# A change to a kernel

A Trainium2 kernel in raw Bass. Each change is traced through the code before it is run; then its result is given, and at the end why.

## The inputs

From the reference program:

~~~python
kernel_name = 'mk_vit_tower_d1_tok_img768_r4_f3a22c'
~~~

The reference program's inputs, by name, type and shape:

~~~text
x: float32 [8, 3, 96, 96]
L0_tok_w: float32 [192, 3, 8, 8]
L0_tok_b: float32 [192]
L0_attn_W_in: float32 [192, 902]
L0_attn_conv_w: float32 [512, 4]
L0_attn_conv_b: float32 [512]
L0_attn_dt_bias: float32 [6]
L0_attn_A_log: float32 [6]
L0_attn_D: float32 [6]
L0_attn_norm_w: float32 [384]
L0_attn_W_out: float32 [384, 192]
L0_ffn_ln1_w: float32 [192]
L0_ffn_ln1_b: float32 [192]
L0_ffn_ln2_w: float32 [192]
L0_ffn_ln2_b: float32 [192]
L0_ffn_attn_qkv_w: float32 [192, 576]
L0_ffn_attn_qkv_b: float32 [576]
L0_ffn_attn_proj_w: float32 [192, 192]
L0_ffn_attn_proj_b: float32 [192]
L0_ffn_w_g: float32 [192, 8]
L0_ffn_exp_fc_w: float32 [8, 192, 768]
L0_ffn_exp_fc_b: float32 [8, 1, 768]
L0_ffn_exp_proj_w: float32 [8, 768, 192]
L0_ffn_exp_proj_b: float32 [8, 1, 192]
~~~

## The kernel

This version passes the check below. Parts that the changes do not touch are left out, as marked.

~~~python
from contextlib import ExitStack
import concourse.bass as bass
from concourse import mybir
ALU = mybir.AluOpType
ACT = mybir.ActivationFunctionType
F32 = mybir.dt.float32
BF16 = mybir.dt.bfloat16
I32 = mybir.dt.int32
AX = mybir.AxisListType
IMAGES = 8
CHANNELS, SIDE, PATCH = 3, 96, 8
GRID = SIDE // PATCH
TOKENS = GRID * GRID
T = TOKENS // 2
TILES = 2 * IMAGES
D = 192
HALF = D // 2
# ... lines 18 to 22 left out
TAPS = 4
D_PROJ = 2 * D_INNER + 2 * STATE + HEADS
AHEADS, AHEAD = 12, 16
PAD = 32
GROUPS = AHEADS // 4
EXPERTS = 8
CAP = 360
CHUNK = CAP // 3
FF = 4 * D
FT = FF // 128
ROW = D + EXPERTS + 1
# ... lines 34 to 40 left out
def tower(nc, a, out):
    with ExitStack() as ctx:
        def sb(name, shape, dt=F32):
            return ctx.enter_context(nc.sbuf_tensor(name, shape, dt))
        def over(arena, at, shape, dt=F32):
# ... lines 46 to 49 left out
            end = at + (size if dt == F32 else size // 2)
            view = arena[0:shape[0], at:end]
# ... lines 52 to 54 left out
        def sem(name):
            return ctx.enter_context(nc.semaphore(name))
        xslots = nc.dram_tensor("xslots", [SLOTS, ROW], F32, kind="Internal").ap()
        ysum = nc.dram_tensor("ysum", [NTOK + CAP, D], F32, kind="Internal").ap()
        ps = ctx.enter_context(nc.psum_tensor("ps", [128, 8, 512], F32))
        arena_p = sb("arena_p", [128, 2 * GROUPS * 12 * T])
        xin, n = over(arena_p, 0, [HALF, 2, NTOK])
        rnd = arena_p[0:HALF, n:2 * n]
        probs, n = over(arena_p, 0, [T, GROUPS, 4, 3, T])
        probsT, _ = over(arena_p, n, [T, GROUPS, 4, 3, T])
# ... lines 65 to 77 left out
        xd, _ = over(arena_q, 0, [T, TILES, ROW])
        ident = sb("ident", [128, 128])
        identb = sb("identb", [128, 128], BF16)
        r_le_t = sb("r_le_t", [T, T], BF16)
        r_gt_s = sb("r_gt_s", [T, T], BF16)
# ... lines 83 to 88 stand in the diff
        revw = sb("revw", [T, TILES, EXPERTS])
        restart = sb("restart", [T, EXPERTS * 2 * TILES])
        win = sb("win", [HALF, 2, D_PROJ])
        cw = sb("cw", [128, NCH, TAPS])
        cb = sb("cb", [128, NCH])
# ... lines 94 to 98 left out
        ln1w = sb("ln1w", [HALF, 2])
        ln1b = sb("ln1b", [HALF, 2])
        ln2w = sb("ln2w", [T, D])
        ln2b = sb("ln2b", [T, D])
        wqkv = sb("wqkv", [HALF, 2, 3 * D])
# ... lines 104 to 110 stand in the diff
        fcb = sb("fcb", [128, EXPERTS * FT])
        pjb = sb("pjb", [CHUNK, EXPERTS * D])
        win_tok = sb("win_tok", [HALF, 2, D])
        rndw = sb("rndw", [HALF, 2 * D])
        wqT = sb("wqT", [HALF, 2, D], BF16)
# ... lines 116 to 152 left out
        yg = sb("yg", [128, 3, TOKENS])
        ysq = sb("ysq", [128, 3, TOKENS])
        msq = sb("msq", [T, 2])
        rms = sb("rms", [T, 2])
        xh = sb("xh", [T, 2, 2, D])
# ... lines 158 to 168 stand in the diff
        x2T = sb("x2T", [HALF, 2, TOKENS])
        base = sb("base", [T, 2, D])
        lg = sb("lg", [T, TILES, EXPERTS])
        top = sb("top", [T, 2, TILES])
        cand = sb("cand", [T, TILES, EXPERTS])
# ... lines 174 to 179 left out
        before = sb("before", [T, EXPERTS, 2 * TILES])
# ... lines 181 to 192 left out
        fill = sb("fill", [CHUNK, 3, ROW])
# ... lines 194 to 199 left out
        s_part = sem("s_part")
# ... lines 201 to 253 left out
        s_h1 = sem("s_h1")
        s_conv_step = sem("s_conv_step")
        s_y_step = sem("s_y_step")
        s_var1 = sem("s_var1")
        s_rstd1 = sem("s_rstd1")
# ... lines 259 to 267 stand in the diff
        s_pT = sem("s_pT")
# ... lines 269 to 276 stand in the diff
        s_based = sem("s_based")
        s_var2 = sem("s_var2")
        s_rstd2 = sem("s_rstd2")
        s_x2 = sem("s_x2")
        s_xd = sem("s_xd")
        s_x2T = sem("s_x2T")
        s_x2Te = sem("s_x2Te")
        s_lgp = sem("s_lgp")
        s_lg = sem("s_lg")
        s_ln_step = sem("s_ln_step")
        s_max_step = sem("s_max_step")
        s_x1_step = sem("s_x1_step")
        s_ao_step = sem("s_ao_step")
# ... lines 290 to 314 left out
        def bc(ap, n):
            return ap.unsqueeze(len(ap.shape)).to_broadcast(list(ap.shape) + [n])
        def bc_at(ap, at, n):
            v = ap.unsqueeze(at)
            s = list(v.shape)
            s[at] = n
            return v.to_broadcast(s)
        def imgs(t, i):
            return t[:, bass.ds(i * 2, 2), :]
        def tile(t, i, j):
            return t[:, bass.ds(i * 2 + j, 1), :].rearrange("t o d -> t (o d)")
        def run_slots(eng, slot):
            slot(0, 0, True, False)
            with eng.Fori(1, IMAGES - 2, 2) as i:
# ... lines 329 to 331 left out
        class Chain:
            def __init__(self, eng, s, i, per):
                self.eng, self.s, self.i, self.per, self.n = eng, s, i, per, 0
            def __call__(self, ins):
                self.n += 1
                ins.then_inc(self.s, 1)
                self.eng.wait_ge(self.s, self.i * self.per + self.n)
# ... lines 339 to 345 stand in the diff
                sp.dma_start(dst, src).then_inc(s, 16)
            for c in range(2):
                load(xin[:, c, 0:NTOK // 2], a["patches"][c * HALF:(c + 1) * HALF, 0:NTOK // 2], s_x)
            load(win[:], a["L0_attn_W_in"].rearrange("(c p) n -> p c n", p=HALF), s_par)
            load(cw[:], a["L0_attn_conv_w"].rearrange("(c p) k -> p c k", p=128), s_par)
            load(cb[:], a["conv_b"], s_par)
            load(dskip[:], a["d_skip"], s_par)
            load(normw[:], a["norm_w"], s_par)
            load(wout[:], a["L0_attn_W_out"].rearrange("(c p) n -> p c n", p=128), s_par)
            load(wqkv[:], a["L0_ffn_attn_qkv_w"].rearrange("(c p) n -> p c n", p=HALF), s_part)
            sp.wait_ge(s_const, 1)
            load(ysum[NTOK:NTOK + CAP, :].rearrange("(c p) d -> p c d", p=CHUNK), fill[:, :, 0:D], s_based)
# ... lines 358 to 367 stand in the diff
            def load_weights(e, p):
                load(fcw[:, p, :, :], a["L0_ffn_exp_fc_w"][e].rearrange("(c p) f -> p c f", p=HALF), s_ew[p])
                load(pjw[:, p, :, :], a["L0_ffn_exp_proj_w"][e].rearrange("(f p) d -> p f d", p=128), s_ew[p])
            with sp.Fori(0, IMAGES - 1, 2) as i:
                for p in range(2):
                    sp.wait_ge(s_xc, i + p + 1)
                    load(cT[:, :], xc[STATE:128, p, NCH - 1, :], s_cT)
            sp.wait_ge(s_wo, IMAGES)
            load_weights(0, 0)
            load_weights(1, 1)
            with sp.Fori(0, IMAGES - 1, 2) as i:
                for p in range(2):
                    sp.wait_ge(s_base, i + p + 1)
                    load(ysum[bass.ds((i + p) * TOKENS, TOKENS), :].rearrange("(j t) d -> t j d", t=T), base[:], s_based)
            def load_rows(e, p):
                load(xs[:, p, :, :], xslots[bass.ds(e * CAP, CAP), :].rearrange("(c p) n -> p c n", p=CHUNK), s_ex[p])
# ... lines 384 to 386 left out
            with sp.Fori(0, EXPERTS - 3, 2) as e:
                for p in range(2):
# ... lines 389 to 391 left out
                    load(fcw[:, p, :, :], fw, s_ew[p])
                    load(pjw[:, p, :, :], pw, s_ew[p])
# ... lines 394 to 396 left out
            load(out.rearrange("b t d -> (b t) d"), ysum[0:NTOK, :], s_out)
            sp.wait_ge(s_out, 16)
        @block.scalar
        def _(act):
            def load(dst, src, s):
                act.dma_start(dst, src).then_inc(s, 16)
            act_f = nc.scalar.activation
            for c in range(2):
                load(xin[:, c, NTOK // 2:], a["patches"][c * HALF:(c + 1) * HALF, NTOK // 2:], s_x)
            load(win_tok[:], a["patch_w"].rearrange("(c p) d -> p c d", p=HALF), s_w)
            for dst, name in ((tokb, "L0_tok_b"), (dtb, "L0_attn_dt_bias"), (alog, "L0_attn_A_log"),
                              (ln2w, "L0_ffn_ln2_w"), (ln2b, "L0_ffn_ln2_b"), (projb, "L0_ffn_attn_proj_b")):
                load(dst[:], a[name].rearrange("(o d) -> o d", o=1).to_broadcast(list(dst.shape)), s_w)
            act.wait_ge(s_w, 16 * 7)
            act_f(aexp[:], alog[:], ACT.Exp).then_inc(s_aexp, 1)
            act.wait_ge(s_rnd, 1)
            act_f(wqT[:].rearrange("p c k -> p (c k)"), rndw[:], ACT.Copy, bias=-MAGIC)
            act_f(xqT[:].rearrange("p c t -> p (c t)"), rnd, ACT.Copy, bias=-MAGIC).then_inc(s_q, 1)
            for b in range(IMAGES):
                act.wait_ge(s_hnT, b + 1)
                act_f(hnT[:, :, b * TOKENS:(b + 1) * TOKENS],
                      ps[0:HALF, b % 2, 0:2 * TOKENS].rearrange("k (c t) -> k c t", c=2), ACT.Copy).then_inc(s_hnTe, 1)
            act.wait_ge(s_dtT, 1)
            act_f(dtT[:].rearrange("h (n t) -> h n t", n=3), ps[0:HEADS, 2:5, 0:NTOK // 3], ACT.Copy).then_inc(s_dtTe, 1)
            act.wait_ge(s_dabs, 1)
            act_f(dexp[:], dabs[:], ACT.Exp, scale=-1.0).then_inc(s_dexp, 1)
            act.wait_ge(s_donep, 1)
            act_f(dlog[:], donep[:], ACT.Ln).then_inc(s_dlog, 1)
            def square(m):
                act.wait_ge(s_yg, m + 1)
                act_f(ysq[:], yg[:], ACT.Square).then_inc(s_ysq, 1)
            def ssm_slot(i, p, first, last):
                act.wait_ge(s_proj, i * 3 + 2)
                act.wait_ge(s_conv, i)
                act_f(xpad[:, 0:3, TAPS - 1:], ps[:, 1, 0:3 * TOKENS].rearrange("k (c t) -> k c t", c=3), ACT.Copy)
                act_f(xpad[:, 3, TAPS - 1:], ps[:, 2, 0:TOKENS], ACT.Copy).then_inc(s_xpad, 1)
                act.wait_ge(s_seg, i + 1)
                act.wait_ge(s_mix, i)
                act_f(decay[:].rearrange("s k h t -> s k (h t)"), ps[0:T, 5:8, 0:HEADS * T], ACT.Exp).then_inc(s_decay, 1)
                if not first:
                    square(i - 1)
                act.wait_ge(s_proj, i * 3 + 3)
                act_f(sz[:, p, :, :].rearrange("k c t -> k (c t)"), ps[:, 0, 0:3 * TOKENS], ACT.Silu).then_inc(s_z, 1)
                act.wait_ge(s_conv, i + 1)
                act_f(xc[:, p, :, :], conv[:], ACT.Silu).then_inc(s_xc, 1)
# ... lines 442 to 472 stand in the diff
                for f in range(FT):
                    if f == 0:
                        act.wait_ge(s_pj, e)
                    act.wait_ge(s_fc, e * FT + (f + 1))
                    act_f(hid[:, f, :], ps[:, 2 + (2 * p + f) % 4, 0:CAP], ACT.Gelu,
                          bias=fcb[:, bass.ds(e * FT + f, 1)]).then_inc(s_gelu, 1)
            run_slots(act, exp_slot)
        @block.gpsimd
        def _(pool):
            g = nc.gpsimd
            g.memset(ident[:], 0.0)
            g.memset(identb[:], 0.0)
# ... lines 485 to 488 left out
            g.memset(maskneg[:], 0.0)
            g.memset(restart[:], 1.0)
            g.memset(fill[:], 0.0)
            g.memset(onesb[:], 1.0)
            g.memset(onecol[:], 1.0)
            g.memset(minus_half[:], -0.5)
# ... lines 495 to 505 stand in the diff
                            pattern=[[-1, T]], channel_multiplier=1)
            g.affine_select(out=r_lt_t[:], in_=r_lt_t[:], compare_op=ALU.is_gt, fill=0.0, base=0,
                            pattern=[[1, T]], channel_multiplier=-1)
            g.affine_select(out=causal[:, 0:3:2, :], in_=causal[:, 0:3:2, :], compare_op=ALU.is_ge, fill=0.0,
                            base=0, pattern=[[0, 2], [1, T]], channel_multiplier=-1)
            g.affine_select(out=maskneg[:, 0:3:2, :], in_=maskneg[:, 0:3:2, :], compare_op=ALU.is_ge, fill=-1e30,
                            base=0, pattern=[[0, 2], [-1, T]], channel_multiplier=1)
            g.affine_select(out=restart[:], in_=restart[:], compare_op=ALU.not_equal, fill=0.0,
                            base=0, pattern=[[0, EXPERTS], [1, 2 * TILES]], channel_multiplier=0)
            for e in range(EXPERTS):
                g.memset(revw[:, :, e], float(EXPERTS - e))
            g.iota(fill[:, :, TOKCOL].bitcast(I32), pattern=[[CHUNK, 3]], base=NTOK, channel_multiplier=1
                   ).then_inc(s_const, 1)
            pool.wait_ge(s_const, 1)
            for e in range(EXPERTS):
                pool.dma_start(xslots[e * CAP:(e + 1) * CAP, :].rearrange("(c p) n -> p c n", p=CHUNK), fill[:]
# ... lines 522 to 527 left out
            pool.wait_ge(s_par, 16 * NPAR)
            g.tensor_tensor(wout[:], wout[:], bc(normw[:], D), ALU.mult)
            pool.wait_ge(s_part, 16 * NPART)
            scale = float(AHEAD) ** -0.5
            for k in range(2):
                for c in range(2):
                    src = wqkv[:, c, k * D:(k + 1) * D].rearrange("p (h d) -> p h d", d=AHEAD)
                    g.tensor_scalar(wqk[:, c, k, :, 0:AHEAD], src, 1.0 if k else scale, None, ALU.mult)
            g.tensor_scalar(qkb[:, 0, :], qkb[:, 0, :], scale, None, ALU.mult).then_inc(s_prep, 1)
# ... lines 537 to 540 left out
            def ssm_slot(i, p, first, last):
                pool.wait_ge(s_seg, i)
                for k in range(3):
                    ins = g.tensor_tensor(amask[:, k], bc_at(bc_at(r_le_t[:], 1, HEADS), 1, 2),
                                          bc(asplit[:, k, bass.ds(i * 2, 2), :], T), ALU.mult)
                ins.then_inc(s_amask, 1)
                if not first:
                    pow_rms(i - 1)
            run_slots(pool, ssm_slot)
            pow_rms(IMAGES - 1)
            def rstd_ln(i):
                for n in range(2):
                    pool.wait_ge(s_var1, i * 2 + (n + 1))
                    g.tensor_tensor(rstd[:], veps[:], minus_half[:, 0:2], ALU.pow).then_inc(s_rstd1, 1)
            def after_attention(m):
                pool.wait_ge(s_x1, m + 1)
                pool.wait_ge(s_based, (m + 1) * 16)
                g.tensor_tensor(base[:], x1[:], imgs(h, m), ALU.add).then_inc(s_base, 1)
                pool.wait_ge(s_var2, m + 1)
                g.tensor_tensor(rstd[:], veps[:], minus_half[:, 0:2], ALU.pow).then_inc(s_rstd2, 1)
                pool.wait_ge(s_x2, m + 1)
                g.tensor_copy(xd[:, bass.ds(m * 2, 2), 0:D], x2[:]).then_inc(s_xd, 1)
# ... lines 563 to 572 stand in the diff
            pool.wait_ge(s_slot, 1)
            pool.wait_ge(s_xd, IMAGES)
            pool.wait_ge(s_tokcol, 1)
            pool.wait_ge(s_fillx, 16 * EXPERTS)
# ... lines 577 to 581 left out
            pool.wait_ge(s_based, 16 * (IMAGES + 1))
            def exp_slot(e, p, first, last):
# ... lines 584 to 586 left out
                g.tensor_tensor(sparep[:], onecol[0:1, :], onecol[0:1, :], ALU.mult).then_inc(s_relay, 1)
                for c in range(3):
                    g.indirect_dma_start(out=ysum[:, :],
                                         out_offset=bass.IndirectOffsetOnAxis(
                                             ap=xs[:, p, c, TOKCOL:TOKCOL + 1].bitcast(I32), axis=0),
                                         in_=og[:, p, c, :], in_offset=None, compute_op=ALU.add).then_inc(s_add, 16)
            run_slots(pool, exp_slot)
        @block.vector
        def _(dve):
            v = nc.vector
            dve.wait_ge(s_x, 16 * 4)
            v.tensor_reduce(absmax[0:HALF, 0:1], xin.rearrange("x c t -> x (c t)"), AX.X, ALU.max,
                            apply_absolute_value=True).then_inc(s_absmax, 1)
            dve.wait_ge(s_w, 16 * 7)
            v.tensor_reduce(absmax[0:HALF, 1:2], win_tok[:].rearrange("p j k -> p (j k)"), AX.X, ALU.max,
                            apply_absolute_value=True).then_inc(s_absmax, 1)
            dve.wait_ge(s_absall, 1)
            link = Chain(dve, s_a0, 0, 99)
            link(v.tensor_scalar(scales[0:HALF, :], absall[0:HALF, :], 1e-8, 1.0 / QMAX, ALU.max, ALU.mult))
            v.tensor_tensor(sxw[0:HALF, :], scales[0:HALF, 0:1], scales[0:HALF, 1:2], ALU.mult)
            link(v.reciprocal(inv[0:HALF, :], scales[0:HALF, :]))
# ... lines 608 to 623 left out
            dve.wait_ge(s_h, IMAGES)
# ... lines 625 to 631 left out
            for j in range(TILES):
                v.tensor_scalar(hn[:, j, :], h[:, j, :], mv_all[:, j, 0:1], rstd_all[:, j:j + 1],
                                ALU.subtract, ALU.mult).then_inc(s_hn, 1)
# ... lines 635 to 656 left out
            dve.wait_ge(s_par, 16 * NPAR)
            dve.wait_ge(s_const, 1)
            def gate_y(m, q):
                step = Chain(dve, s_y_step, m, 1)
# ... lines 661 to 665 left out
                v.tensor_tensor(yg[:], yg[:], sz[:, q], ALU.mult).then_inc(s_yg, 1)
            def residual(m):
                dve.wait_ge(s_wo, m + 1)
                v.tensor_scalar(msq[:], ps[0:T, 4, 400:402], 1.0 / D_INNER, EPS, ALU.mult, ALU.add).then_inc(s_msq, 1)
                dve.wait_ge(s_rms, m + 1)
                for j in range(2):
                    ins = v.scalar_tensor_tensor(out=tile(h, m, j), in0=ps[0:T, 4, j * D:(j + 1) * D],
                                                 scalar=rms[:, j:j + 1], in1=tile(h, m, j), op0=ALU.mult, op1=ALU.add)
                ins.then_inc(s_h1, 1)
            def ssm_slot(i, p, first, last):
                step = Chain(dve, s_conv_step, i, TAPS - 1)
                dve.wait_ge(s_xpad, i + 1)
                dve.wait_ge(s_xc, i)
                for k in range(TAPS):
                    for c in range(NCH):
                        if k == 0:
                            ins = v.tensor_scalar(conv[:, c, :], xpad[:, c, 0:TOKENS], cw[:, c, 0:1], cb[:, c:c + 1],
                                                  ALU.mult, ALU.add)
                        else:
                            ins = v.scalar_tensor_tensor(out=conv[:, c, :], in0=xpad[:, c, k:k + TOKENS],
                                                         scalar=cw[:, c, k:k + 1], in1=conv[:, c, :],
                                                         op0=ALU.mult, op1=ALU.add)
                    if k < TAPS - 1:
                        step(ins)
                step.close()
                ins.then_inc(s_conv, 1)
                if not first:
# ... lines 693 to 695 left out
                for j in range(2):
                    ins = v.tensor_tensor(dtx[:, p, j], ps[0:T, j, 0:D_INNER].rearrange("t (h d) -> t h d", h=HEADS),
                                          bc(tile(dt, i, j), HEAD), ALU.mult)
                ins.then_inc(s_dtx, 1)
                dve.wait_ge(s_cb, i + 1)
                v.tensor_tensor(cbm[:], ps[0:T, 2, TOKENS:TOKENS + 3 * T].rearrange("s (k t) -> s k t", k=3),
                                causal[:], ALU.mult).then_inc(s_cbm, 1)
                dve.wait_ge(s_cbm, i + 1)
                dve.wait_ge(s_decay, i + 1)
                v.tensor_tensor(mix[:, p], decay[:], bc_at(cbm[:], 2, HEADS), ALU.mult).then_inc(s_mix, 1)
# ... lines 706 to 712 stand in the diff
                v.memset(spare[:], 0.0)
# ... lines 714 to 780 stand in the diff
            for k in range(2):
                link(v.tensor_reduce(top[:, k, :], src[:], AX.X, ALU.max))
                link(v.tensor_tensor(cand[:], src[:], bc(top[:, k, :], EXPERTS), ALU.is_equal))
                link(v.tensor_tensor(cand2[:], cand[:], revw[:], ALU.mult))
                link(v.tensor_reduce(pick[:, k, :], cand2[:], AX.X, ALU.max))
                link(v.tensor_tensor(hotb[:, k], revw[:], bc(pick[:, k, :], EXPERTS), ALU.is_equal))
                if k == 0:
                    link(v.scalar_tensor_tensor(out=lg2[:], in0=hotb[:, 0], scalar=-3e38, in1=lg[:],
                                                op0=ALU.mult, op1=ALU.add))
                    src = lg2
            v.tensor_tensor(pdiff[:], top[:, 1, :], top[:, 0, :], ALU.subtract).then_inc(s_pd, 1)
# ... lines 792 to 795 left out
            link(v.tensor_tensor_scan(incl[:].rearrange("t e n -> t (e n)"), restart[:],
                                      tot[:].rearrange("t e n -> t (e n)"), 0.0, ALU.mult, ALU.add))
            link(v.tensor_tensor(before[:], incl[:], tot[:], ALU.subtract))
            link(v.tensor_tensor(before[:], before[:], prev, ALU.add))
            link(v.tensor_tensor(rankm[:], before[:].rearrange("t e n -> t n e"),
                                 hotb[:].rearrange("t k j e -> t (k j) e"), ALU.mult))
            link(v.tensor_reduce(rank[:], rankm[:], AX.X, ALU.add))
            v.tensor_scalar(late[:], rank[:], float(CAP), OUT_OF_RANGE, ALU.is_ge, ALU.mult)
            link(v.scalar_tensor_tensor(out=slotf[:], in0=pick[:].rearrange("t k j -> t (k j)"), scalar=-float(CAP),
                                        in1=rank[:], op0=ALU.mult, op1=ALU.add))
            link(v.scalar_tensor_tensor(out=slotf[:], in0=slotf[:], scalar=float(EXPERTS * CAP), in1=late[:],
                                        op0=ALU.add, op1=ALU.add))
# ... lines 808 to 810 left out
            link(v.reciprocal(p1[:], psum1[:]))
            link(v.tensor_tensor(p2[:], p1[:], pexp[:], ALU.mult))
            v.tensor_tensor(g1[:], hotb[:, 0], bc(p1[:], EXPERTS), ALU.mult)
            link(v.tensor_tensor(g2[:], hotb[:, 1], bc(p2[:], EXPERTS), ALU.mult))
            v.tensor_tensor(xd[:, :, GATE0:GATE0 + EXPERTS], g1[:], g2[:], ALU.add).then_inc(s_gate, 1)
# ... lines 816 to 822 left out
            def exp_slot(e, p, first, last):
# ... lines 824 to 827 left out
                bias = pjb[:, bass.ds(e * D, D)]
                v.tensor_tensor(ob[:, 0:2, :], ps[0:CHUNK, 6, 0:2 * D].rearrange("s (c d) -> s c d", c=2),
                                bc_at(bias, 1, 2), ALU.add)
                v.tensor_tensor(ob[:, 2, :], ps[0:CHUNK, 7, 0:D], bias, ALU.add).then_inc(s_ob, 1)
# ... lines 832 to 838 left out
        def _(pe):
            mm, tr = nc.tensor.matmul, nc.tensor.transpose
            pe.wait_ge(s_const, 1)
            pe.wait_ge(s_q, 1)
            for b in range(IMAGES):
                if b >= 2:
                    pe.wait_ge(s_h, b - 1)
                for j in range(2):
                    at = b * TOKENS + j * T
# ... lines 848 to 851 left out
            for b in range(IMAGES):
# ... lines 853 to 855 left out
                for c in range(2):
                    for j in range(2):
                        at = c * TOKENS + j * T
                        ins = tr(ps[0:HALF, b % 2, at:at + T], hn[:, 2 * b + j, c * HALF:(c + 1) * HALF], ident[0:T, 0:T])
                ins.then_inc(s_hnT, 1)
            pe.wait_ge(s_par, 16 * NPAR)
            pe.wait_ge(s_hnTe, IMAGES)
# ... lines 863 to 873 left out
            def scan_out(m, q):
                pe.wait_ge(s_mix, m + 1)
                for hd in range(HEADS):
                    r = slice(64 * (hd % 2), 64 * (hd % 2) + 64)
                    at = (hd // 2) * TOKENS
# ... lines 879 to 892 left out
            def ssm_slot(i, p, first, last):
                pe.wait_ge(s_dtx, i)
                pe.wait_ge(s_cbm, i)
                def project(bank, n, c0):
                    for c in range(n):
                        w = (c0 + c) * 128
                        for k in range(2):
                            ins = mm(ps[:, bank, c * TOKENS:(c + 1) * TOKENS], win[:, k, w:w + 128],
# ... lines 901 to 907 left out
                for k in range(3):
                    mm(ps[0:T, 5, 0:HEADS * T], r_gt_s[:], amask[:, k, 0], start=k == 0, stop=k == 2)
                for k in range(3):
                    mm(ps[0:T, 7, 0:HEADS * T], r_gt_s[:], amask[:, k, 1], start=k == 0, stop=k == 2)
                for k in range(3):
                    mm(ps[0:T, 6, 0:HEADS * T], r_gt_s[:],
                       amask[:, k, 0, :, T - 1:T].to_broadcast([T, HEADS, T]), start=k == 0, stop=False)
                for k in range(3):
                    ins = mm(ps[0:T, 6, 0:HEADS * T], onesb[:], amask[:, k, 1], start=False, stop=k == 2)
                ins.then_inc(s_seg, 1)
                if not first:
# ... lines 919 to 921 left out
                for j in range(2):
                    for c in range(3):
                        ins = tr(ps[0:T, j, c * 128:(c + 1) * 128], xc[:, p, c, j * T:(j + 1) * T], ident[:])
                ins.then_inc(s_xsT, 1)
                pe.wait_ge(s_cT, (i + 1) * 16)
                mm(ps[0:T, 2, TOKENS:2 * TOKENS], xc[0:STATE, p, 3, 0:T], cT[:, :], start=True, stop=True)
                mm(ps[0:T, 2, 2 * TOKENS:2 * TOKENS + T], xc[0:STATE, p, 3, T:TOKENS], cT[:, T:TOKENS],
                   start=True, stop=True).then_inc(s_cb, 1)
            run_slots(pe, ssm_slot)
            scan_out(IMAGES - 1, 1)
# ... lines 932 to 951 stand in the diff
                    for j in range(2):
                        at = c * TOKENS + j * T
                        ins = tr(ps[0:HALF, 4, at:at + T], x2[:, j, c * HALF:(c + 1) * HALF], ident[0:T, 0:T])
                ins.then_inc(s_x2T, 1)
            def router(m):
                pe.wait_ge(s_x2Te, m + 1)
                for j in range(2):
                    for c in range(2):
# ... lines 960 to 1034 stand in the diff
            hot = hotb[:].rearrange("t k j e -> t (k j e)")
            mm(ps[0:T, 0, 0:2 * TILES * EXPERTS], r_lt_t[:], hot, start=True, stop=True)
            mm(ps[0:T, 1, 0:2 * TILES * EXPERTS], onesb[:], hot, start=True, stop=True).then_inc(s_pre, 1)
            def rows_in(e, p, n):
                pe.wait_ge(s_ex[p], n * 16)
                for c in range(2):
                    for k in range(3):
                        ins = tr(ps[0:HALF, c, k * CHUNK:(k + 1) * CHUNK], xs[:, p, k, c * HALF:(c + 1) * HALF],
                                 ident[0:CHUNK, 0:CHUNK])
# ... lines 1044 to 1046 left out
            def exp_slot(e, p, first, last):
                half = 1 if first else 4 if last else None
# ... lines 1049 to 1051 left out
                for f in range(FT):
                    if not first or f > 3:
                        pe.wait_ge(s_gelu, e * FT + (f - 3))
                    for c in range(2):
                        ins = mm(ps[:, 2 + (2 * p + f) % 4, 0:CAP], fcw[:, p, c, f * 128:(f + 1) * 128], xsT[:, p, c, :],
                                 start=c == 0, stop=c == 1)
                    ins.then_inc(s_fc, 1)
                if not last:
                    rows_in(e + 1, 1 - p, 1 if first else (e + (3 if p else 2)) // 2)
                pe.wait_ge(s_gelu, e * FT + FT)
                pe.wait_ge(s_ob, e)
                for k in range(3):
                    for f in range(FT):
                        ins = mm(ps[0:CHUNK, 6 + k // 2, (k % 2) * D:(k % 2) * D + D],
# ... lines 1066 to 1104 left out
~~~

## The check

Each version is built for the chip and then run in the instruction-level simulator with its race detector on. The run must end, and the outputs must be finite and agree with the reference within bounds. A version can fail by a data race, a semaphore race, a deadlock, NaN or inf, wrong values, a read of memory that it has not written, or a refusal by the build. The simulator fills memory that was never written with NaN and refuses most reads of bytes that still belong to an earlier tile.

## Change 1, to the kernel above

~~~diff
--- before.py
+++ after.py
@@ -83,6 +83,7 @@
         r_lt_t = sb("r_lt_t", [T, T], BF16)
         onesb = sb("onesb", [T, T], BF16)
         onecol = sb("onecol", [128, 1])
+        sumrow = sb("sumrow", [128, 128])
         causal = sb("causal", [T, 3, T])
         maskneg = sb("maskneg", [T, 3, T], BF16)
         minus_half = sb("minus_half", [T, TILES])
@@ -104,7 +105,7 @@
         wqk = sb("wqk", [HALF, 2, 2, AHEADS, PAD])
         qkb = sb("qkb", [128, 2, GROUPS])
         vb = sb("vb", [T, D])
-        projw = sb("projw", [HALF, 2, D])
+        projw = sb("projw", [128, GROUPS, D])
         projb = sb("projb", [T, D])
         wg = sb("wg", [HALF, 2, EXPERTS])
         tokb = sb("tokb", [T, D])
@@ -158,11 +159,11 @@
         xT = sb("xT", [HALF, 2, TOKENS])
         qs = sb("qs", [128, GROUPS, TOKENS])
         ks = sb("ks", [128, GROUPS, TOKENS])
-        vaug = sb("vaug", [T, 2, AHEADS, AHEAD + 1])
+        vaug = sb("vaug", [T, 2, AHEADS, PAD])
         smax = sb("smax", [T, 4, 2])
-        rden = sb("rden", [T, 2 * AHEADS])
-        ao = sb("ao", [T, 2, D])
-        aoT = sb("aoT", [HALF, 2, TOKENS])
+        rden = sb("rden", [128, GROUPS, TOKENS])
+        pvs = yg
+        att = ysq
         x1 = sb("x1", [T, 2, D])
         xh2 = sb("xh2", [T, 2, D])
         x2 = sb("x2", [T, 2, D])
@@ -259,9 +260,12 @@
         s_xh = sem("s_xh")
         s_xhT = sem("s_xhT")
         s_xT = sem("s_xT")
-        s_qk = sem("s_qk")
+        s_q1 = sem("s_q1")
+        s_k1 = sem("s_k1")
+        s_q2 = sem("s_q2")
+        s_k2 = sem("s_k2")
         s_v = sem("s_v")
-        s_qkv = sem("s_qkv")
+        s_vaug = sem("s_vaug")
         s_s = sem("s_s")
         s_sub = sem("s_sub")
         s_exp = sem("s_exp")
@@ -269,8 +273,8 @@
         s_pTe = sem("s_pTe")
         s_pv = sem("s_pv")
         s_ao = sem("s_ao")
-        s_aoT = sem("s_aoT")
-        s_aoTe = sem("s_aoTe")
+        s_pvs = sem("s_pvs")
+        s_sel = sem("s_sel")
         s_pr = sem("s_pr")
         s_x1 = sem("s_x1")
         s_base = sem("s_base")
@@ -339,7 +343,7 @@
             def close(self):
                 assert self.n == self.per, (self.n, self.per)
         block = ctx.enter_context(nc.Block())
-        NPAR, NPART = 6, 11
+        NPAR, NPART = 6, 14
         @block.sync
         def _(sp):
             def load(dst, src, s):
@@ -358,10 +362,11 @@
             sp.wait_ge(s_padb, 1)
             for g in range(4):
                 load(qkb[PAD * g:PAD * g + AHEAD, :, :], a["qk_b"][g], s_part)
+                load(projw[PAD * g:PAD * g + AHEAD, :, :],
+                     a["L0_ffn_attn_proj_w"].rearrange("(c g r) n -> g r c n", g=4, r=AHEAD)[g], s_part)
             load(ln1w[:], a["ln1_w"], s_part)
             load(ln1b[:], a["ln1_b"], s_part)
             load(fcb[:], a["fc_b"], s_part)
-            load(projw[:], a["L0_ffn_attn_proj_w"].rearrange("(c p) n -> p c n", p=HALF), s_part)
             load(wg[:], a["L0_ffn_w_g"].rearrange("(c p) n -> p c n", p=HALF), s_part)
             load(vb[:], a["L0_ffn_attn_qkv_b"][2 * D:3 * D].rearrange("(o d) -> o d", o=1).to_broadcast([T, D]), s_part)
             load(pjb[:], a["L0_ffn_exp_proj_b"].rearrange("e o d -> o (e d)").to_broadcast([CHUNK, EXPERTS * D]), s_moeb)
@@ -442,31 +447,44 @@
             run_slots(act, ssm_slot)
             square(IMAGES - 1)
             act.wait_ge(s_part, 16 * NPART)
-            def att_ao(m):
-                act.wait_ge(s_aoT, m + 1)
-                act_f(aoT[:], ps[0:HALF, 4, 0:2 * TOKENS].rearrange("k (c t) -> k c t", c=2), ACT.Copy).then_inc(s_aoTe, 1)
-            def att_x2(m):
-                act.wait_ge(s_x2T, m + 1)
-                act_f(x2T[:], ps[0:HALF, 4, 0:2 * TOKENS].rearrange("k (c t) -> k c t", c=2), ACT.Copy).then_inc(s_x2Te, 1)
-            def att_slot(i, p, first, last):
-                act.wait_ge(s_xhT, i + 1)
+            def enter_T(m):
+                act.wait_ge(s_xhT, m + 1)
                 for c in range(2):
                     ins = act_f(xT[:, c, :], ps[0:HALF, 4, c * TOKENS:(c + 1) * TOKENS], ACT.Identity,
                                 bias=ln1b[:, c:c + 1], scale=ln1w[:, c:c + 1])
                 ins.then_inc(s_xT, 1)
-                if not first:
-                    att_ao(i - 1)
+            def weighted(m):
+                act.wait_ge(s_pv, m + 1)
+                act_f(pvs[:].rearrange("p c t -> p (c t)"), ps[:, 7, 0:GROUPS * TOKENS], ACT.Copy).then_inc(s_pvs, 1)
+            def att_x2(m):
+                act.wait_ge(s_x2T, m + 1)
+                act_f(x2T[:], ps[0:HALF, 4, 0:2 * TOKENS].rearrange("k (c t) -> k c t", c=2), ACT.Copy).then_inc(s_x2Te, 1)
+            def logits(m):
+                act.wait_ge(s_lgp, m + 1)
+                act_f(imgs(lg, m), ps[0:T, 4, 0:2 * EXPERTS].rearrange("t (j e) -> t j e", j=2), ACT.Copy).then_inc(s_lg, 1)
+            def att_slot(i, p, first, last):
+                if not first:
+                    weighted(i - 1)
+                act.wait_ge(s_q1, i + 1)
                 for c in range(GROUPS):
-                    act.wait_ge(s_sub, i * 3 + (c + 1))
-                    act_f(probs[:, c], probs[:, c], ACT.Exp).then_inc(s_exp, 1)
-                    act.wait_ge(s_pT, i * 3 + (c + 1))
-                    act_f(probsT[:, c].rearrange("s (b g) k t -> s b (g k t)", b=2),
+                    ins = act_f(qs[:, c, :], ps[:, 5, c * TOKENS:(c + 1) * TOKENS], ACT.Identity, bias=qkb[:, 0, c:c + 1])
+                ins.then_inc(s_q2, 1)
+                for r in range(3):
+                    act.wait_ge(s_sub, i * 3 + (r + 1))
+                    act_f(probs[:, r], probs[:, r], ACT.Exp).then_inc(s_exp, 1)
+                    act.wait_ge(s_pT, i * 3 + (r + 1))
+                    act_f(probsT[:, r].rearrange("s (b g) k t -> s b (g k t)", b=2),
                           ps[0:T, 5:7, 0:6 * T], ACT.Copy).then_inc(s_pTe, 1)
-                    if c == 0 and not first:
-                        att_x2(i - 1)
+                    if r == 1 and not last:
+                        enter_T(i + 1)
+                if not first:
+                    att_x2(i - 1)
+                    logits(i - 1)
+            enter_T(0)
             run_slots(act, att_slot)
-            att_ao(IMAGES - 1)
+            weighted(IMAGES - 1)
             att_x2(IMAGES - 1)
+            logits(IMAGES - 1)
             act.wait_ge(s_pd, 1)
             act_f(pexp[:], pdiff[:], ACT.Exp).then_inc(s_pe, 1)
             def exp_slot(e, p, first, last):
@@ -495,11 +513,15 @@
             g.memset(xpad[:, :, 0:TAPS - 1], 0.0)
             g.memset(vaug[:], 1.0)
             g.memset(wqk[:], 0.0)
+            g.memset(projw[:], 0.0)
+            g.memset(sumrow[:], 0.0)
             g.memset(qkb[:], 0.0).then_inc(s_padb, 1)
             pool.wait_ge(s_padb, 1)
             for m in (ident, identb):
                 g.affine_select(out=m[:], in_=m[:], compare_op=ALU.not_equal, fill=1.0, base=0,
                                 pattern=[[-1, 128]], channel_multiplier=1)
+            g.affine_select(out=sumrow[:], in_=sumrow[:], compare_op=ALU.not_equal, fill=1.0, base=-AHEAD,
+                            pattern=[[-PAD, 4], [0, PAD]], channel_multiplier=1)
             g.affine_select(out=r_le_t[:], in_=r_le_t[:], compare_op=ALU.is_ge, fill=0.0, base=0,
                             pattern=[[1, T]], channel_multiplier=-1)
             g.affine_select(out=r_gt_s[:], in_=r_gt_s[:], compare_op=ALU.is_gt, fill=0.0, base=0,
@@ -563,10 +585,10 @@
             rstd_ln(0)
             g.iota(xd[:, :, TOKCOL].bitcast(I32), pattern=[[T, TILES]], base=0, channel_multiplier=1).then_inc(s_tokcol, 1)
             def att_slot(i, p, first, last):
-                if not first:
-                    after_attention(i - 1)
                 if not last:
                     rstd_ln(i + 1)
+                if not first:
+                    after_attention(i - 1)
             run_slots(pool, att_slot)
             after_attention(IMAGES - 1)
             pool.wait_ge(s_gate, 1)
@@ -706,7 +728,7 @@
             run_slots(dve, ssm_slot)
             gate_y(IMAGES - 1, 1)
             residual(IMAGES - 1)
-            def normalise(step, src, dst, s_var_, s_rstd_, count):
+            def spread(step, src, s_var_):
                 v.memset(spare[:], 0.0)
                 v.bn_stats(stats[:, 0, :], src(0))
                 step(v.bn_stats(stats[:, 1, :], src(1)))
@@ -714,67 +736,78 @@
                 v.bn_aggr(mv[:, 0, :], stats[:, 0, :])
                 step(v.bn_aggr(mv[:, 1, :], stats[:, 1, :]))
                 v.tensor_scalar_add(veps[:], mv[:, :, 1], EPS).then_inc(s_var_, 1)
+            def normalise(src, dst, s_rstd_, count):
                 dve.wait_ge(s_rstd_, count)
                 for j in range(2):
                     ins = v.tensor_scalar(dst(j), src(j), mv[:, j, 0:1], rstd[:, j:j + 1], ALU.subtract, ALU.mult)
                 return ins
             def enter(i, p):
                 step = Chain(dve, s_ln_step, i, 5)
-                step(normalise(step, lambda j: tile(h, i, j), lambda j: tile(u, i, j), s_var1, s_rstd1, i * 2 + 1))
-                normalise(step, lambda j: tile(u, i, j), lambda j: xh[:, p, j, :], s_var1, s_rstd1, i * 2 + 2
-                          ).then_inc(s_xh, 1)
+                spread(step, lambda j: tile(h, i, j), s_var1)
+                step(normalise(lambda j: tile(h, i, j), lambda j: tile(u, i, j), s_rstd1, i * 2 + 1))
+                spread(step, lambda j: tile(u, i, j), s_var1)
+                normalise(lambda j: tile(u, i, j), lambda j: xh[:, p, j, :], s_rstd1, i * 2 + 2).then_inc(s_xh, 1)
                 step.close()
-            def after_attention(m):
+            def softmax_shift(step, i, r):
+                dve.wait_ge(s_s, i * 3 + (r + 1))
+                if r < 2:
+                    sc = ps[0:T, 2 * r:2 * r + 2, 0:6 * T].rearrange("t b (c s) -> t b c s", c=2)
+                    own, both = sc[:, :, :, 0:T], sc[:, :, :, T:3 * T]
+                    top4 = smax[:].rearrange("t (b c) j -> t b c j", b=2)
+                    to = probs[:, r].rearrange("t (b c) k s -> t b c (k s)", b=2)
+                else:
+                    own, both, top4 = ps[0:T, 0:4, 0:T], ps[0:T, 0:4, T:3 * T], smax
+                    to = probs[:, r].rearrange("t g k s -> t g (k s)")
+                v.tensor_reduce(top4[..., 0], own, AX.X, ALU.max)
+                step(v.tensor_reduce(top4[..., 1], both, AX.X, ALU.max))
+                v.tensor_tensor(to[..., 0:T], own, bc(top4[..., 0], T), ALU.subtract)
+                v.tensor_tensor(to[..., T:3 * T], both, bc(top4[..., 1], 2 * T), ALU.subtract).then_inc(s_sub, 1)
+            def attended(m):
+                step = Chain(dve, s_ao_step, m, 1)
+                dve.wait_ge(s_sel, m + 1)
+                step(v.reciprocal(rden[:].rearrange("p c t -> p (c t)"), ps[:, 4, 0:GROUPS * TOKENS]))
+                v.tensor_tensor(att[:], pvs[:], rden[:], ALU.mult).then_inc(s_ao, 1)
+            def after_attention(m, between=None):
                 step = Chain(dve, s_x1_step, m, 5)
                 dve.wait_ge(s_pr, m + 1)
                 step(v.tensor_tensor(x1[:], ps[0:T, 4, 0:2 * D].rearrange("t (j d) -> t j d", j=2),
                                      bc_at(projb[:], 1, 2), ALU.add))
                 v.tensor_tensor(x1[:], x1[:], imgs(u, m), ALU.add).then_inc(s_x1, 1)
                 dve.wait_ge(s_x1, m + 1)
-                step(normalise(step, lambda j: x1[:, j, :], lambda j: xh2[:, j, :], s_var2, s_rstd2, m + 1))
+                spread(step, lambda j: x1[:, j, :], s_var2)
+                if between:
+                    between()
+                step(normalise(lambda j: x1[:, j, :], lambda j: xh2[:, j, :], s_rstd2, m + 1))
                 step(v.tensor_tensor(xh2[:], xh2[:], bc_at(ln2w[:], 1, 2), ALU.mult))
                 v.tensor_tensor(x2[:], xh2[:], bc_at(ln2b[:], 1, 2), ALU.add).then_inc(s_x2, 1)
                 step.close()
-            def logits(m):
-                dve.wait_ge(s_lgp, m + 1)
-                v.tensor_copy(imgs(lg, m), ps[0:T, 4, 0:2 * EXPERTS].rearrange("t (j e) -> t j e", j=2)).then_inc(s_lg, 1)
             def att_slot(i, p, first, last):
-                dve.wait_ge(s_qk, i + 1)
-                for k, dst in ((0, qs), (1, ks)):
-                    v.tensor_tensor(dst[:], ps[:, 5 + k, 0:GROUPS * TOKENS].rearrange("p (c t) -> p c t", c=GROUPS),
-                                    bc(qkb[:, k, :], TOKENS), ALU.add)
+                if not last:
+                    enter(i + 1, 1 - p)
+                dve.wait_ge(s_k1, i + 1)
+                v.tensor_tensor(ks[:], ps[:, 6, 0:GROUPS * TOKENS].rearrange("p (c t) -> p c t", c=GROUPS),
+                                bc(qkb[:, 1, :], TOKENS), ALU.add).then_inc(s_k2, 1)
                 dve.wait_ge(s_v, i + 1)
                 v.tensor_tensor(vaug[:, :, :, 0:AHEAD],
                                 ps[0:T, 7, 0:2 * D].rearrange("t (j h d) -> t j h d", j=2, d=AHEAD),
-                                bc_at(vb[:], 1, 2).rearrange("t j (h d) -> t j h d", d=AHEAD), ALU.add).then_inc(s_qkv, 1)
-                step = Chain(dve, s_max_step, i, GROUPS)
-                for c in range(GROUPS):
-                    dve.wait_ge(s_s, i * 3 + (c + 1))
-                    v.tensor_reduce(smax[:, :, 0], ps[0:T, 0:4, 0:T], AX.X, ALU.max)
-                    step(v.tensor_reduce(smax[:, :, 1], ps[0:T, 0:4, T:3 * T], AX.X, ALU.max))
-                    v.tensor_tensor(probs[:, c, :, 0, :], ps[0:T, 0:4, 0:T], bc(smax[:, :, 0], T), ALU.subtract)
-                    v.tensor_tensor(probs[:, c, :, 1:3, :].rearrange("t g k s -> t g (k s)"), ps[0:T, 0:4, T:3 * T],
-                                    bc(smax[:, :, 1], 2 * T), ALU.subtract).then_inc(s_sub, 1)
-                    if c == 0 and not first:
-                        after_attention(i - 1)
+                                bc_at(vb[:], 1, 2).rearrange("t j (h d) -> t j h d", d=AHEAD), ALU.add).then_inc(s_vaug, 1)
+                if not first:
+                    attended(i - 1)
+                step = Chain(dve, s_max_step, i, 3)
+                softmax_shift(step, i, 0)
+                softmax_shift(step, i, 1)
+                if first:
+                    softmax_shift(step, i, 2)
+                else:
+                    after_attention(i - 1, lambda: softmax_shift(step, i, 2))
                 step.close()
-                if not first:
-                    logits(i - 1)
-                if not last:
-                    enter(i + 1, 1 - p)
-                dve.wait_ge(s_pv, i + 1)
-                step = Chain(dve, s_ao_step, i, 1)
-                pv = ps[0:T, 7, 0:2 * AHEADS * (AHEAD + 1)].rearrange("t (n e) -> t n e", e=AHEAD + 1)
-                step(v.reciprocal(rden[:], pv[:, :, AHEAD]))
-                v.tensor_tensor(ao[:].rearrange("t j (h d) -> t (j h) d", d=AHEAD), pv[:, :, 0:AHEAD],
-                                bc(rden[:], AHEAD), ALU.mult).then_inc(s_ao, 1)
             dve.wait_ge(s_prep, 1)
             dve.wait_ge(s_part, 16 * NPART)
             dve.wait_ge(s_h1, IMAGES)
             enter(0, 0)
             run_slots(dve, att_slot)
+            attended(IMAGES - 1)
             after_attention(IMAGES - 1)
-            logits(IMAGES - 1)
             link = Chain(dve, s_r_step, 0, 99)
             dve.wait_ge(s_lg, IMAGES)
             src = lg
@@ -932,20 +965,24 @@
             pe.wait_ge(s_prep, 1)
             pe.wait_ge(s_part, 16 * NPART)
             pe.wait_ge(s_h1, IMAGES)
-            def att_out_T(m):
+            def weight_sums(m):
+                pe.wait_ge(s_pvs, m + 1)
+                mm(ps[:, 4, 0:GROUPS * TOKENS], sumrow[:], pvs[:].rearrange("p c t -> p (c t)"), start=True, stop=True
+                   ).then_inc(s_sel, 1)
+            def att_project(m):
                 pe.wait_ge(s_ao, m + 1)
+                for j in range(2):
+                    for c in range(GROUPS):
+                        ins = mm(ps[0:T, 4, j * D:(j + 1) * D], att[:, c, j * T:(j + 1) * T], projw[:, c, :],
+                                 start=c == 0, stop=c == GROUPS - 1)
+                ins.then_inc(s_pr, 1)
+            def enter_T(m, p):
+                pe.wait_ge(s_xh, m + 1)
                 for c in range(2):
                     for j in range(2):
                         at = c * TOKENS + j * T
-                        ins = tr(ps[0:HALF, 4, at:at + T], ao[:, j, c * HALF:(c + 1) * HALF], ident[0:T, 0:T])
-                ins.then_inc(s_aoT, 1)
-            def att_project(m):
-                pe.wait_ge(s_aoTe, m + 1)
-                for j in range(2):
-                    for c in range(2):
-                        ins = mm(ps[0:T, 4, j * D:(j + 1) * D], aoT[:, c, j * T:(j + 1) * T], projw[:, c, :],
-                                 start=c == 0, stop=c == 1)
-                ins.then_inc(s_pr, 1)
+                        ins = tr(ps[0:HALF, 4, at:at + T], xh[:, p, j, c * HALF:(c + 1) * HALF], ident[0:T, 0:T])
+                ins.then_inc(s_xhT, 1)
             def router_T(m):
                 pe.wait_ge(s_x2, m + 1)
                 for c in range(2):
@@ -960,75 +997,89 @@
                         ins = mm(ps[0:T, 4, j * EXPERTS:(j + 1) * EXPERTS], x2T[:, c, j * T:(j + 1) * T], wg[:, c, :],
                                  start=c == 0, stop=c == 1)
                 ins.then_inc(s_lgp, 1)
+            rounds = [[(2 * r + n // 2, n % 2) for n in range(4)] for r in range(2)] + [[(n, 2) for n in range(4)]]
             def att_slot(i, p, first, last):
-                pe.wait_ge(s_xh, i + 1)
-                for c in range(2):
-                    for j in range(2):
-                        at = c * TOKENS + j * T
-                        ins = tr(ps[0:HALF, 4, at:at + T], xh[:, p, j, c * HALF:(c + 1) * HALF], ident[0:T, 0:T])
-                ins.then_inc(s_xhT, 1)
                 pe.wait_ge(s_xT, i + 1)
                 if not first:
-                    att_out_T(i - 1)
                     pe.wait_ge(s_pTe, i * 3)
                 for k in range(2):
                     for c in range(GROUPS):
                         for f in range(2):
                             w = wqk[:, f, k, 4 * c:4 * c + 4, :].rearrange("p h d -> p (h d)")
                             ins = mm(ps[:, 5 + k, c * TOKENS:(c + 1) * TOKENS], w, xT[:, f, :], start=f == 0, stop=f == 1)
-                ins.then_inc(s_qk, 1)
+                    ins.then_inc(s_k1 if k else s_q1, 1)
+                if not first:
+                    pe.wait_ge(s_pvs, i)
                 for j in range(2):
                     for f in range(2):
                         ins = mm(ps[0:T, 7, j * D:(j + 1) * D], xT[:, f, j * T:(j + 1) * T], wqkv[:, f, 2 * D:3 * D],
                                  start=f == 0, stop=f == 1)
                 ins.then_inc(s_v, 1)
                 if not first:
-                    att_project(i - 1)
-                def scores(c):
-                    pe.wait_ge(s_sub, i * 3 + c)
-                    for g in range(4):
-                        mm(ps[0:T, g, 0:3 * T], identb[0:T, 0:T], maskneg[:].rearrange("t k s -> t (k s)"),
-                           start=True, stop=False)
-                    for g in range(4):
-                        r = slice(PAD * g, PAD * g + PAD)
-                        mm(ps[0:T, g, 0:T], qs[r, c, 0:T], ks[r, c, 0:T], start=False, stop=False)
-                        ins = mm(ps[0:T, g, T:3 * T], qs[r, c, T:TOKENS], ks[r, c, :], start=False, stop=True)
+                    weight_sums(i - 1)
+                def scores(r):
+                    heads = 2 if r < 2 else 1
+                    for bank in sorted({g for g, c in rounds[r]}):
+                        mm(ps[0:T, bank, 0:heads * 3 * T].rearrange("t (c s) -> t c s", c=heads), identb[0:T, 0:T],
+                           bc_at(maskneg[:].rearrange("t k s -> t (k s)"), 1, heads), start=True, stop=False)
+                    for g, c in rounds[r]:
+                        quad = slice(PAD * g, PAD * g + PAD)
+                        at = c * 3 * T if r < 2 else 0
+                        mm(ps[0:T, g, at:at + T], qs[quad, c, 0:T], ks[quad, c, 0:T], start=False, stop=False)
+                        ins = mm(ps[0:T, g, at + T:at + 3 * T], qs[quad, c, T:TOKENS], ks[quad, c, :],
+                                 start=False, stop=heads == 1 or c == 1)
                     ins.then_inc(s_s, 1)
-                def weigh(c):
-                    pe.wait_ge(s_exp, i * 3 + (c + 1))
-                    if c:
-                        pe.wait_ge(s_pTe, i * 3 + c)
-                    for g in range(4):
+                def turn(r):
+                    pe.wait_ge(s_exp, i * 3 + (r + 1))
+                    if r:
+                        pe.wait_ge(s_pTe, i * 3 + r)
+                    for n in range(4):
                         for k in range(3):
-                            at = ((g % 2) * 3 + k) * T
-                            ins = tr(ps[0:T, 5 + g // 2, at:at + T], probs[:, c, g, k, :], ident[0:T, 0:T])
+                            at = ((n % 2) * 3 + k) * T
+                            ins = tr(ps[0:T, 5 + n // 2, at:at + T], probs[:, r, n, k, :], ident[0:T, 0:T])
                     ins.then_inc(s_pT, 1)
-                    pe.wait_ge(s_pTe, i * 3 + (c + 1))
-                    for g in range(4):
-                        hd = 4 * c + g
-                        E1 = AHEAD + 1
-                        mm(ps[0:T, 7, hd * E1:(hd + 1) * E1], probsT[:, c, g, 0, :], vaug[:, 0, hd, :], start=True, stop=True)
-                        at = (AHEADS + hd) * E1
-                        mm(ps[0:T, 7, at:at + E1], probsT[:, c, g, 1, :], vaug[:, 0, hd, :], start=True, stop=False)
-                        ins = mm(ps[0:T, 7, at:at + E1], probsT[:, c, g, 2, :], vaug[:, 1, hd, :], start=False, stop=True)
-                    if c == GROUPS - 1:
+                def weigh(r):
+                    pe.wait_ge(s_pTe, i * 3 + (r + 1))
+                    for g, c in sorted(rounds[r], key=lambda head: head[1]):
+                        n = rounds[r].index((g, c))
+                        quad = slice(PAD * g, PAD * g + PAD)
+                        at = c * TOKENS
+                        mm(ps[quad, 7, at:at + TOKENS], vaug[:, 0, 4 * c + g, :],
+                           probsT[:, r, n, 0:2, :].rearrange("s k t -> s (k t)"), start=True, stop=False)
+                        ins = mm(ps[quad, 7, at + T:at + TOKENS], vaug[:, 1, 4 * c + g, :], probsT[:, r, n, 2, :],
+                                 start=False, stop=True)
+                    if r == 2:
                         ins.then_inc(s_pv, 1)
-                pe.wait_ge(s_qkv, i + 1)
+                pe.wait_ge(s_q2, i + 1)
+                pe.wait_ge(s_k2, i + 1)
                 scores(0)
                 scores(1)
+                if not first:
+                    att_project(i - 1)
+                turn(0)
+                pe.wait_ge(s_sub, i * 3 + 2)
+                scores(2)
+                pe.wait_ge(s_vaug, i + 1)
                 weigh(0)
+                turn(1)
+                if not first:
+                    pe.wait_ge(s_x1, i)
+                if not last:
+                    enter_T(i + 1, 1 - p)
+                weigh(1)
+                turn(2)
+                if not last:
+                    pe.wait_ge(s_xT, i + 2)
                 if not first:
                     router_T(i - 1)
-                scores(2)
-                weigh(1)
+                weigh(2)
                 if not first:
                     router(i - 1)
-                weigh(2)
+            enter_T(0, 0)
             run_slots(pe, att_slot)
-            att_out_T_wait = IMAGES - 1
-            pe.wait_ge(s_lg, IMAGES - 1)
-            att_out_T(att_out_T_wait)
+            weight_sums(IMAGES - 1)
             att_project(IMAGES - 1)
+            pe.wait_ge(s_x1, IMAGES)
             router_T(IMAGES - 1)
             router(IMAGES - 1)
             pe.wait_ge(s_pd, 1)
~~~

### Trace

1. Hunks in order.
 - Buffers: `sumrow` [128,128] is new. `projw` becomes [128,3,192], `vaug` gets rows of 32, and `rden` becomes [128,3,144]. `ao` and `aoT` go, and `pvs`/`att` alias `yg`/`ysq`.
 - Semaphores: `s_qk`, `s_qkv`, `s_aoT` and `s_aoTe` go. `s_q1`, `s_k1`, `s_q2`, `s_k2`, `s_vaug`, `s_pvs` and `s_sel` come. `NPART` goes 11→14.
 - SP: four quadrant loads of `projw`.
 - ACT: `enter_T`, `weighted`, `logits`, and `qs` from bank 5.
 - Pool: memsets, the `sumrow` select, and slot order swapped.
 - DVE: `spread`/`normalise` split, `softmax_shift`, `attended`.
 - PE: `weight_sums`, new `att_project`, `enter_T`, rounds, `turn`, `weigh`.

2. Space. Growth per partition is 512+768+1440+1632 bytes, less 1536+1152, so +1664 bytes. The total cannot be formed from the printed lines. Semaphores grow by three.

3. `s_part` count: wqkv 1, qkb 4, projw 4, ln1w, ln1b, fcb, wg, vb. That is 14, so 16*14 is met exactly. The `projw` memset precedes the `qkb` memset that raises `s_padb`, and SP waits for it before loading. `sumrow` is selected before `s_const`, for which PE waits first.

4. `projw` layout. `"(c g r) n -> g r c n"` puts row c*64+g*16+r at partition 32g+r, group c. Head 4c+g is the head whose q and k sit there (`4 * c:4 * c + 4`) and whose V is `vaug[:, 0, 4 * c + g, :]`. The pad rows of `projw` stay 0. The same rows of `att` hold sum/sum, which is finite, so they add nothing.

5. `sumrow`: -16 + p - 32a is 0 only at p = 16+32a, so columns 32a..32a+31 pick row 16 of quadrant a. That row is column 16 of `vaug`, still 1.0 because V writes only `0:AHEAD`. The result is the softmax denominator on all 32 rows of the quadrant.

6. Rounds. r=0 gives (0,0),(0,1),(1,0),(1,1) in banks 0,1. r=1 gives g=2,3 in banks 2,3. r=2 gives g=0..3, c=2. DVE reads `2 * r:2 * r + 2` at 0:432, with n = 2b+c, the order of the list. Each of 12 heads appears once, so `ps[:, 7, 0:432]` is fully written before `weighted` reads it. 432 floats fit a bank of 512.

7. Accumulation bits. In scores the mask starts all the columns of a bank that the round uses (432 in rounds 0 and 1, 216 in round 2), and later writes have `start=False`. In `weigh`, each quadrant finishes group c (start, then add on columns T..2T) before c+1 starts. The later start clears only bits, as the PSUM page of the Trainium skill states, so earlier data stays. The k=0,1 chunks use V tile 0 for queries 0 and 1, and k=2 adds V tile 1: the same sums as before.

8. Do scores still wait for their readers after losing `s_sub`? Slot i first waits `s_pTe >= 3i`. That comes after pT, after exp, after `s_sub` 3i, so all of slot i-1 has been read. `scores(2)` waits `s_sub` 3i+2. In slot 0, `s_h1 >= 8` covers the banks' earlier readers.

9. Banks 5, 6 and 7. Slot i's q,k writes follow `s_pTe` 3i. `turn(0)` follows `s_q2`, `s_k2`. `turn(1)` and `turn(2)` wait `s_pTe` 3i+1 and 3i+2. V into bank 7 waits `s_pvs` i, and `weigh(0)` waits `s_vaug` i+1. Middle trip i=3: pTe 9, pvs 3, vaug 4. Consistent.

10. Bank 4 in slot i: `weight_sums(i-1)` waits `s_pvs` i, which ACT raises after its `logits(i-2)`, an earlier instruction of a strict FIFO queue. `att_project` waits `s_ao` i, after the reciprocal's read. `enter_T(i+1)` waits `s_x1` i. `router_T` waits `s_xT` i+2. `router` waits `s_x2Te` i. For i=1 the former user is `enter_T(1)`, closed by `s_xT` 2 in slot 0. In slot 7 there is no enter, and `s_x1` 7 stands before `router_T(6)`. In the tail, `s_pvs` 8 follows `logits(6)`, and `s_x1` 8 precedes `router_T(7)`.

11. Aliases. `pvs(0)` is written after `s_pv` 1, past every SSM matmul that reads `yg`. `pvs(i-1)` overwrites what `attended(i-2)` read. PE passed `s_ao` i-1 in slot i-1 before raising `s_pv` i. `att` is rewritten after `s_sel` i, issued after `att_project(i-2)`, and matmuls complete in order. ACT now reads the scaled `qkb`, and PE's `s_prep` wait precedes `s_q1`.

12. Buffers reused: `xT` is rewritten after `s_xhT` i+2, behind q,k,v of slot i. `vaug` follows `s_v`, behind the former `weigh(2)`. `probs` and `probsT` are indexed by r and follow `s_s` and `s_pT`. `xh` halves alternate. `lg` moves to ACT, and DVE waits `s_lg` 8.

13. Deadlock? In slot i DVE runs enter, ks, vaug, attended, shifts 0 and 1, x1, spread, shift 2, and the rest. Shift 2 needs `scores(2)`, which needs `turn(0)` and `s_sub` 3i+2, both already supplied. ACT's `enter_T(i+1)` after r=1 needs PE past `turn(1)` and `s_x1` i, raised before shift 2. PE's `turn(2)` then gets exp 3i+3. `router_T` needs x2, which needs Pool's rstd2, after rstd_ln(i+1), already served. Pool's `s_based` 16(m+1) is fed by the fill load and earlier base stores. No cycle.

14. Chains: enter 2+1+2=5; after_attention 1+2+1+1=5; shifts 3; attended 1. All close. `mv`, `rstd`, `veps` stay untouched by the shift put between spread and normalise.

15. `smax` between shifts 0 and 1: the subtract of round 0 reads it, and then `tensor_reduce` of round 1 writes it. `scores(1)` no longer waits `s_sub`, so no semaphore separates them. Is this a race? It is a write after a read on one engine. The VectorE page says the queue is strict FIFO and warns that the drain does not cover a read-after-write, but this second instruction writes only what the first has streamed in. The next op starts after the pipe empties, so values are safe; the detector's treatment stays a residual doubt. Rounds 1→2 are ordered by `s_sub` 3i+2.

16. Operands: shift views have three free dims in rounds 0 and 1, two in round 2, and one PSUM input. Outputs at partitions 0/32/64/96 are legal column tiles. Scores keep one 32-row tile per bank.

17. Weighing. No certain fault was found. The riskiest new access is the `smax` rewrite, held by DVE order alone. The next is bank 4, closed by `pe.wait_ge(s_pvs, m + 1)` and `pe.wait_ge(s_x1, i)`. The forecast is a pass, with a data race as the main alternative.

Verdict before the run: it passes the check (chance of passing: 77 in 100).

### Result

The version failed with a data race.

~~~text
RaceCondition: Single-core race (core 0)
WRITE(smax) without proper synchronization with prior op READ(smax) which is DVE instruction #336, but this WRITE is only synchronized with DVE instructions through #335.
Prior Instruction I-1432 : DVE TensorTensor wait:S[s_max_step]>=1 out=[dt.float32@arena_p_set:[[5184, 72], [216, 4], [1, 72]]] in=[dt.float32@ps_set:[[4096, 72], [512, 2], [216, 2], [1, 72]], dt.float32@smax_set:[[8, 72], [2, 4], [0, 72]]] op=AluOpType.subtract 
Current Instruction I-1435 : DVE TensorReduce wait:S[s_s]>=2 out=[dt.float32@smax_set:[[8, 72], [2, 4]]] in=[dt.float32@ps_set+1024:[[4096, 72], [512, 2], [216, 2], [1, 72]]] op=AluOpType.max axis=AxisListType.X 
~~~

## Trying a fix

Step 15 found this spot and took it for safe. Prior I-1432 is round 0's own subtract, DVE #336, reading `smax`. Current I-1435 is round 1's first reduce, offset 1024 being bank 2; its `s_s` >= 2 leaves DVE ordered only through #335. Round 1 needs a wait on `s_sub`.

~~~diff
--- before.py
+++ after.py
@@ -751,4 +751,5 @@
             def softmax_shift(step, i, r):
                 dve.wait_ge(s_s, i * 3 + (r + 1))
+                dve.wait_ge(s_sub, i * 3 + r)
                 if r < 2:
                     sc = ps[0:T, 2 * r:2 * r + 2, 0:6 * T].rearrange("t b (c s) -> t b c s", c=2)
~~~

Before round r of slot i, DVE has issued exactly 3i+r increments of `s_sub`, each on a round's last subtract, so the wait is met by completed work and orders both `smax` reads before the rewrite. It cannot deadlock, and the next increment is issued after it. No count or space changes. The remaining risk is a second fault hidden until now in the rounds, bank 4 or the aliases; recounting found none. Chance of passing: 82 in 100.

The patched version passed the check.

The run confirms that DVE's wait on `s_sub` removes the reported race and that no other fault fails the check; the patched version was not run on a chip. It cures the fault. Only round 1 needs the new wait: rounds 0 and 2 were already ordered. "Round 1 needs a wait on `s_sub`" is too strong, since separate bytes per round would also serve.

## Why change 1 failed

The rule that decides the case comes from the message: under this race detector, queue order on DVE does not order a write after an earlier read, so a semaphore path or an explicit drain must. Before the change, `pe.wait_ge(s_sub, i * 3 + c)` inside `scores(c)` carried that order back to DVE through `s_s`.

Chip harm is unclear. The Trainium skill's TensorE page calls the DVE queue strict FIFO. The VectorE page describes a drain after every op, but says an op that is not held starts earlier, and with no semaphore between two ops it measures only read-after-write. One further subtract stands between the pair, so harm is unlikely.

The trace in hindsight. Step 15 reached the exact pair and wrote "no semaphore separates them", then closed it with "The next op starts after the pipe empties, so values are safe". That dropped the VectorE page's qualification that an op not held starts earlier. Its claim that the write touches "only what the first has streamed in" has no printed support. It also credits "strict FIFO" to the VectorE page, while the TensorE and PSUM pages are the ones that say it.

The code itself pointed the other way. The removed `scores(c)` waited on `s_sub` before every round, while the new one keeps such a wait only before `scores(2)`. Step 8 asked what losing that wait meant, but only for the PSUM banks, not for `smax`, which the same wait protected. Step 12's list of reused buffers omits `smax`.

Step 17 inherits the error: it puts the pair down as "held by DVE order alone" and still forecasts a pass.

The recounted numbers hold: +1664 bytes, 14 loads, three more semaphores, chains of 5, 5, 3 and 1. Rounds 1→2 are ordered by `s_sub` 3i+2, as step 15 says. The patched version leaves all of these as they were.

To carry over. When a change removes or moves a cross-engine wait such as the one on `s_sub`, list every buffer whose reuse it ordered, small scratch on the signalling engine included. Under this race detector, a DVE rewrite of bytes an earlier DVE op reads needs a semaphore path, an explicit drain or separate bytes.
